# A change to a kernel

A Trainium2 kernel in raw Bass for eight cores. Each change is traced through the code before it is run; then its result is given, and at the end why.

## The inputs

From the reference program:

~~~python
kernel_name = 'mk_seq_postln_d1_jaxref_1024_4cdcf6'
def setup_inputs(seed: int = 0):
    np.random.seed(seed)
    _w = jnp.asarray
    def _L0_attn_setup():
        import jax, jax.numpy as jnp
        import numpy as np
        D_MODEL = 1024
        N_HEADS = 16
        def get_freqs(seq, n_dim):
            inv = 1.0 / 10000.0 ** (jnp.arange(0, n_dim, 2, dtype=jnp.float32) / n_dim)
            pos = jnp.arange(seq, dtype=jnp.float32)
            return pos[:, None] * inv[None, :]
        def rope(x, freq):
            xf = x.astype(jnp.float32)
            x1 = xf[..., 0::2]
            x2 = xf[..., 1::2]
            cos = jnp.cos(freq)[None, :, None, :]
            sin = jnp.sin(freq)[None, :, None, :]
            r1 = x1 * cos - x2 * sin
            r2 = x1 * sin + x2 * cos
            out = jnp.stack([r1, r2], axis=-1).reshape(x.shape)
            return out.astype(x.dtype)
        key = jax.random.key(seed)
        k1, k2, k3, k4, k5 = jax.random.split(key, 5)
        batch, seq = (2, 2048)
        x = jax.random.normal(k1, (batch, seq, D_MODEL), dtype=jnp.float16)
        scale = jnp.float16(0.02)
        qw = jax.random.normal(k2, (D_MODEL, D_MODEL), dtype=jnp.float16) * scale
        kw = jax.random.normal(k3, (D_MODEL, D_MODEL), dtype=jnp.float16) * scale
        vw = jax.random.normal(k4, (D_MODEL, D_MODEL), dtype=jnp.float16) * scale
        ow = jax.random.normal(k5, (D_MODEL, D_MODEL), dtype=jnp.float16) * scale
        return {'x': x, 'qw': qw, 'kw': kw, 'vw': vw, 'ow': ow}
    _L0_attn_in = _L0_attn_setup()
    def _L0_ffn_setup():
        import jax, jax.numpy as jnp
        import numpy as np
        H = 1024
        I = 4096
        E = 4
        LN_EPS = 1e-12
        def _layer_norm(x, gamma, beta, eps=LN_EPS):
            mu = jnp.mean(x, axis=-1, keepdims=True)
            var = jnp.mean(jnp.square(x - mu), axis=-1, keepdims=True)
            return (x - mu) * jax.lax.rsqrt(var + eps) * gamma + beta
        key = jax.random.key(seed)
        ks = jax.random.split(key, 8)
        B, S = (4, 512)
        scale = 0.02
        return {'hidden_states': jax.random.normal(ks[0], (B, S, H), jnp.float32), 'W_router': jax.random.normal(ks[1], (H, E), jnp.float32) * scale, 'W1': jax.random.normal(ks[2], (E, H, I), jnp.float32) * scale, 'b1': jax.random.normal(ks[3], (E, I), jnp.float32) * scale, 'Wo': jax.random.normal(ks[4], (I, H), jnp.float32) * scale, 'bo': jax.random.normal(ks[5], (H,), jnp.float32) * scale, 'ln_gamma': jnp.ones((H,), jnp.float32), 'ln_beta': jnp.zeros((H,), jnp.float32)}
    _L0_ffn_in = _L0_ffn_setup()
    _d = {
        "L0_attn_x": _L0_attn_in["x"],
        "L0_attn_qw": _L0_attn_in["qw"],
        "L0_attn_kw": _L0_attn_in["kw"],
        "L0_attn_vw": _L0_attn_in["vw"],
        "L0_attn_ow": _L0_attn_in["ow"],
        "L0_ffn_W_router": _L0_ffn_in["W_router"],
        "L0_ffn_W1": _L0_ffn_in["W1"],
        "L0_ffn_b1": _L0_ffn_in["b1"],
        "L0_ffn_Wo": _L0_ffn_in["Wo"],
        "L0_ffn_bo": _L0_ffn_in["bo"],
        "L0_ffn_ln_gamma": _L0_ffn_in["ln_gamma"],
        "L0_ffn_ln_beta": _L0_ffn_in["ln_beta"],
    }
    _x0 = _d["L0_attn_x"]
    _d["L0_attn_x"] = jax.random.normal(jax.random.fold_in(jax.random.key(seed), 1), (16, 2048, 1024), dtype=_x0.dtype)
    del _x0
    return _d
~~~

## The kernel

This version passes the check below. Parts that the changes do not touch are left out, as marked.

~~~python
import numpy as np
import concourse.bass as bass
import concourse.mybir as mybir
from concourse.bass_utils import run_bass_kernel_spmd
F32 = mybir.dt.float32
F16 = mybir.dt.float16
I32 = mybir.dt.int32
U8 = mybir.dt.uint8
AF = mybir.ActivationFunctionType
ALU = mybir.AluOpType
AX = mybir.AxisListType
D = 1024
S = 2048
# ... lines 14 to 16 left out
NH = 16
NCH = 8
TG = 512
NTG = S // TG
NP = NH // 2
NGR = NTG * NP
NE = 4
DFF = 4096
NIC = DFF // 128
SCALE = 1.0 / 32.0
# ... lines 27 to 30 left out
NSMALL = 3
NB = NBIG + NSMALL
# ... lines 33 to 39 stand in the diff
    def __init__(self, nc, base, lo, hi):
        self.nc, self.base, self.at, self.hi = nc, base, lo, hi
    def alloc(self, name, shape, dtype):
        per_part = int(np.prod(shape[1:])) * mybir.dt.size(dtype)
        h = self.nc.alloc_sbuf_tensor_at(name, list(shape), dtype, offset=self.base + self.at)
        self.at += (per_part + 31) // 32 * 32
        assert self.at <= self.hi, (name, self.at, self.hi)
        return h
def build():
    nc = bass.Bass("TRN2", target_bir_lowering=False)
    xT_d = nc.dram_tensor("xT", [D, T], F16, kind="ExternalInput").ap()
    xrows_d = nc.dram_tensor("xrows", [T, D], F16, kind="ExternalInput").ap()
    qw_d = nc.dram_tensor("qwq", [4, 128, NCH * 256], F16, kind="ExternalInput").ap()
    kw_d = nc.dram_tensor("kwq", [4, 128, NCH * 256], F16, kind="ExternalInput").ap()
    vw_d = nc.dram_tensor("vwh", [2, 128, NCH * 512], F16, kind="ExternalInput").ap()
    ow_d = nc.dram_tensor("oww", [D, D], F16, kind="ExternalInput").ap()
    wrb_d = nc.dram_tensor("wrb", [128, NE * D], F32, kind="ExternalInput").ap()
    w1_d = nc.dram_tensor("w1r", [NIC, 4, 128, 1024], F32, kind="ExternalInput").ap()
    b1_d = nc.dram_tensor("b1c", [128, 128], F32, kind="ExternalInput").ap()
# ... lines 59 to 66 left out
    gd_d = nc.dram_tensor("gd", [NST, 128, NIC, 2, 128], F16, kind="Internal").ap()
# ... lines 68 to 75 left out
    att_d = nc.inline_tensor(att_np.astype(np.float16), "att_c")
    id32_d = nc.inline_tensor(np.eye(128, dtype=np.float32), "id32_c")
    pp = np.arange(128, dtype=np.float32)
    parts = [("first", np.array([4.0, 3.0, 2.0, 1.0])), ("c256", 256.0 * np.arange(1, 17)),
# ... lines 80 to 89 left out
    kc_d = nc.inline_tensor(np.ascontiguousarray(kc_np), "kc_c")
    tri_np = np.concatenate([np.triu(np.ones((128, 128)), 1), np.ones((128, 128))], axis=1)
    tri_d = nc.inline_tensor(tri_np.astype(np.float16), "tri_c")
    backing = nc.alloc_sbuf_tensor("backing", [128, CAP], U8)
    base = nc.lookup_mloc(backing).addr
    RP = Region(nc, base, 0, FREE0)
# ... lines 96 to 109 stand in the diff
    RA = Region(nc, base, FREE0, E0)
    qT_s = [RA.alloc(f"qT{p}", [128, S], F16) for p in range(NP)]
    kT_s = [RA.alloc(f"kT{p}", [128, S], F16) for p in range(NP)]
    vp_s = RA.alloc("vp", [128, 16 * 1040], F16)
    RX = Region(nc, base, E0, E1)
    xts_s = RX.alloc("xts", [128, NCH * S], F16)
    rt1_s = RX.alloc("rt1", [128, 2 * TG], F32)
    RX = Region(nc, base, E1, CAP)
    wqk_s = [[RX.alloc(f"w{n}{i}", [128, NCH * 256], F16) for n in "qk"] for i in range(2)]
    wv_s = RX.alloc("wv", [128, NCH * 512], F16)
    ccs_s = RX.alloc("ccs", [128, S], F32)
    sss_s = RX.alloc("sss", [128, S], F32)
# ... lines 122 to 130 stand in the diff
    sq16a_s = nc.alloc_sbuf_tensor_at("sq16a", [128, D], F16, offset=base + RE.at)
    t32_s = RE.alloc("t32", [128, TG], F32)
# ... lines 133 to 139 stand in the diff
    X0 = RF.at
    xh_s = RF.alloc("xh", [128, NCH * SLOTS], F16)
    XL0 = RF.at
    xl_s = RF.alloc("xl", [128, NCH * SLOTS], F16)
# ... lines 144 to 147 left out
    X1 = RF.at
    w1t_s = [[RF.alloc(f"w1t{i}_{k}", [128, NE * 128], F16) for k in range(16)]
# ... lines 150 to 152 left out
    G0 = RF.at
    gf_s = [RF.alloc(f"gf{i}", [128, 256], F32) for i in range(3)]
    gst_s = [RF.alloc(f"gst{i}", [128, 512], F16) for i in range(3)]
    b1b_s = RF.alloc("b1b", [128, NB * NIC], F32)
# ... lines 157 to 162 stand in the diff
    ge_s = RR.alloc("ge", [128, NT * NE], F32)
    mx_s = RR.alloc("mx", [128, NT], F32)
    oh_s = RR.alloc("oh", [128, NT * NE], F32)
    ohh_s = RR.alloc("ohh", [128, NT * NE], F16)
    tot_s = RR.alloc("tot", [128, NT * NE], F32)
    cum_s = RR.alloc("cum", [128, NT * NE], F32)
    rk_s = RR.alloc("rk", [128, NT * NE], F32)
    wk_s = RR.alloc("wk", [128, NT * NE], F32)
    sm_s = RR.alloc("sm", [128, 256], F32)
    cmp_s = RR.alloc("cmp", [128, 64], F32)
    be_s = RR.alloc("be", [128, NB * NE], F32)
    bw_s = RR.alloc("bw", [128, NB * NE], F32)
    slotf_s = RR.alloc("slotf", [128, NT], F32)
    sloti_s = RR.alloc("sloti", [128, 3 * NT], I32)
    hl_s = RR.alloc("hl", [128, 2 * NT], F32)
    ohl_s = RR.alloc("ohl", [128, NT * 128], F16)
    eq_s = RR.alloc("eq", [128, NT * NST], F32)
    rh_s = RR.alloc("rh", [128, NT * 2 * NST], F16)
    idf_s = RR.alloc("idf", [128, 4 * NST], F32)
    b1w_s = RR.alloc("b1w", [128, NB * NIC], F32)
# ... lines 183 to 185 left out
    woh_s = RW.alloc("woh", [128, NIC * D], F16)
    wol_s = RW.alloc("wol", [128, NIC * D], F16)
    y_s = [RW.alloc(f"y{i}", [128, D], F32) for i in range(2)]
    sq16_s = RW.alloc("sq16", [128, D], F16)
    gt_s = [nc.alloc_sbuf_tensor_at(f"gt{i}", [128, NIC * 256], F16,
                                    offset=base + X1 + i * 16384) for i in range(2)]
    gam_s, bet_s = [nc.alloc_sbuf_tensor_at(n, [128, D], F32,
                                            offset=base + X1 + 32768 + i * 4096)
                    for i, n in enumerate(("gams", "bets"))]
    bo_s = nc.alloc_sbuf_tensor_at("bos", [128, D], F32, offset=base + G0)
    PA = nc.alloc_psum_tensor("PA", [128, 2048], F32)
    PB = nc.alloc_psum_tensor("PB", [128, 1024], F32)
    PC = nc.alloc_psum_tensor("PC", [128, 1024], F32)
    def sem(name):
        return nc.alloc_semaphore(name=f"sem_{name}")
    d_const = sem("d_const")
# ... lines 202 to 207 left out
    d_rc = sem("d_rc")
# ... lines 209 to 218 left out
    mx_t, mx_v, negc_v, crow_t, crow_k = (sem("mx_t"), sem("mx_v"), sem("negc_v"), sem("crow_t"),
                                          sem("crow_k"))
    sc_t, exp_s, hi_s, hi_v, lo_p, lo_v, pv_t = (
        sem("sc_t"), sem("exp_s"), sem("hi_s"), sem("hi_v"), sem("lo_p"), sem("lo_v"), sem("pv_t"))
    raw_k, rc_v, mul_v, atl_v = sem("raw_k"), sem("rc_v"), sem("mul_v"), sem("atl_v")
    ow_t, z_v, ms_s, var_v, rt_s, x1_v = (sem("ow_t"), sem("z_v"), sem("ms_s"), sem("var_v"),
# ... lines 225 to 237 left out
    def group(s, g):
        return s * NGR + g
    def n_units(g):
        return 4 * (g // NP) + 4
    def unit0(s, g):
        qg, p = g // NP, g % NP
        return s * 320 + NP * 2 * qg * (qg + 1) + p * n_units(g)
    def unit_cols(g, kt):
        return max(0, kt - 4 * (g // NP)) * 128
    def on_act(n):
        return n % 4 != 3
    def acts(n):
# ... lines 250 to 265 stand in the diff
    def bin_tiles(b):
        return [2 * b, 2 * b + 1] if b < NBIG else [NBIG + b]
    def bin_cols(b):
# ... lines 269 to 275 stand in the diff
                        in_=xT_d[:, s * S:(s + 1) * S].rearrange("(d p) t -> p d t", p=128)
                        ).then_inc(d_xts, 16)
        def wqk_load(s, qd):
            if 4 * s + qd >= 2:
                E.wait_ge(proj_t, 32 * s + 8 * (qd - 1))
            for w, src in enumerate((qw_d, kw_d)):
                E.dma_start(out=wqk_s[qd % 2][w][:], in_=src[qd]).then_inc(d_wqk[qd % 2], 16)
        def rotated_out(s, qd, w):
            n = (s * 4 + qd) * 2 + w
            E.wait_ge(rope_v, 4 * (n + 1))
            for j in range(2):
                dst = (qT_s, kT_s)[w][2 * qd + j]
                for hh in range(2):
                    for eo in range(2):
                        r = 64 * j + 32 * hh
                        E.dma_start(out=dst[64 * hh + 32 * eo:64 * hh + 32 * eo + 32, :],
                                    in_=ro_s[w][r:r + 32, eo * S:(eo + 1) * S]
                                    ).then_inc(d_ro[w], 16)
        def sums_out(s, g):
            G = group(s, g)
            E.wait_ge(raw_k, G + 1)
# ... lines 297 to 303 left out
        def recips_back(s, g):
            G = group(s, g)
# ... lines 306 to 308 left out
            E.wait_ge(d_rs, 16 * (G + 1))
            if G:
# ... lines 311 to 318 stand in the diff
                E.dma_start(out=xrow_s[t % 2][:], in_=xrows_d[t * 128:(t + 1) * 128, :]
                            ).then_inc(d_xrow[t % 2], 16)
        for s in range(NSEQ):
            if s == 0:
                xts_load(0)
            else:
                E.wait_ge(pv_t, 320 * s)
                E.wait_ge(lo_v, 80 * s)
# ... lines 327 to 329 left out
                E.wait_ge(ow_t, 16 * s)
            wqk_load(s, 0)
            E.dma_start(out=wv_s[:], in_=vw_d[0]).then_inc(d_wv, 16)
            for dst, srcp in ((ccs_s, cc_d.ap()), (sss_s, ss_d.ap())):
                E.dma_start(out=dst[:], in_=srcp).then_inc(d_cs, 16)
# ... lines 335 to 349 left out
            E.dma_start(out=ow_s[:].rearrange("p (d t) -> p d t", d=NP),
                        in_=ow_d.rearrange("(d p) t -> p d t", p=128)).then_inc(d_ow, 16)
# ... lines 352 to 364 stand in the diff
                E.wait_ge(sll_v, 2 * (k - 1))
            E.dma_start(out=stage_s[k % 2][:], in_=w1_d[k // 4, k % 4]).then_inc(d_slab[k % 2], 16)
# ... lines 367 to 375 left out
        def g_load(st):
            b = st // 2 if st < 2 * NBIG else st - NBIG
            last = (NIC - 1) * NB + b
            for i in range(3):
                n = (last - i) // 3 + 1
# ... lines 381 to 383 left out
            elif st == 1:
# ... lines 385 to 391 left out
        for k in range(NIC):
# ... lines 393 to 399 left out
            elif k == 16:
                g_load(1)
        E.wait_ge(wol_k, NIC)
        for dst, srcp in ((gam_s, gam_d), (bet_s, bet_d)):
            E.dma_start(out=dst[:], in_=srcp).then_inc(d_tail, 16)
        for st in range(2, NST):
            g_load(st)
    def pool_prog(E):
        def lows(s, g, kt):
            n = unit0(s, g) + kt
            if on_act(n):
# ... lines 411 to 420 stand in the diff
            for g in range(NGR):
                for kt in range(n_units(g)):
                    lows(s, g, kt)
                if bursts(g) is not None:
                    for tt in range(4):
                        t = s * 16 + bursts(g) * 4 + tt
# ... lines 427 to 457 left out
        E.dma_start(out=bo_s[:], in_=bo_d).then_inc(d_bo, 16)
# ... lines 459 to 480 left out
                out_scatter(st - 1)
        out_scatter(NST - 1)
# ... lines 483 to 489 stand in the diff
            if w == 0 and tg == 0:
                E.wait_ge(d_wqk[qd % 2], 32 * (2 * s + qd // 2 + 1))
            if u >= 2:
                E.wait_ge(rope_rd, u - 1)
            for dc in range(NCH):
                rhs = xts_s[:, dc * S + tg * TG:dc * S + (tg + 1) * TG]
                for eo in range(2):
                    mm = E.matmul(ps[:, eo * 512:(eo + 1) * 512],
                                  wqk_s[qd % 2][w][:, dc * 256 + eo * 128:dc * 256 + eo * 128 + 128],
                                  rhs, start=(dc == 0), stop=(dc == NCH - 1))
            mm.then_inc(proj_t, 1)
        def v_task(s, half, tt):
            u = s * 32 + half * 16 + tt
            ps = PB[:, (u % 2) * 512:(u % 2) * 512 + 512]
            if tt == 0:
                E.wait_ge(d_wv, 16 * (2 * s + half + 1))
            if u >= 2:
                E.wait_ge(vev_s, u - 1)
            for dc in range(NCH):
                mm = E.matmul(ps, xts_s[:, dc * S + tt * 128:dc * S + (tt + 1) * 128],
                              wv_s[:, dc * 512:(dc + 1) * 512],
                              start=(dc == 0), stop=(dc == NCH - 1))
            mm.then_inc(vproj_t, 1)
        def max_task(s, g, k):
            G, qg, p = group(s, g), g // NP, g % NP
            j, ch = k // (qg + 1), k % (qg + 1)
            n = unit0(s, g) + k
            q0 = qg * 512 + j * 128
# ... lines 518 to 525 stand in the diff
                              kT_s[p][r, ch * 512:ch * 512 + w], start=True, stop=(ch < qg),
                              tile_position=(64 * h, 0))
            if ch == qg:
                for h in range(2):
                    mm = E.matmul(PC[:, h * 512 + 128 * j:h * 512 + 128 * j + 128], id64_s,
                                  mskq_s, start=False, stop=True)
            mm.then_inc(mx_t, 1)
# ... lines 533 to 541 stand in the diff
        def scores(s, g, kt):
            G, qg, p = group(s, g), g // NP, g % NP
            n = unit0(s, g) + kt
            c0 = unit_cols(g, kt)
            ps = PA[:, (n % 2) * 1024:(n % 2) * 1024 + 1024]
            if n >= 2:
                E.wait_ge(exp_s, n - 1)
# ... lines 549 to 555 stand in the diff
                         qT_s[p][r, qg * 512 + c0:qg * 512 + 512], start=True, stop=False,
# ... lines 557 to 563 stand in the diff
                    mm = E.matmul(ps[:, h * 512 + c0:h * 512 + c0 + 128], id64_s, mskt_s,
                                  start=False, stop=True)
            mm.then_inc(sc_t, 1)
        def values(s, g, kt):
            G, p = group(s, g), g % NP
            n = unit0(s, g) + kt
            c0 = unit_cols(g, kt)
            if kt == 0 and G:
                E.wait_ge(raw_k, G)
            for lo in range(2):
                if on_act(n):
# ... lines 575 to 581 stand in the diff
                                  src[:, h * 512 + c0:h * 512 + 512], start=(kt == 0 and lo == 0),
                                  stop=(kt == n_units(g) - 1 and lo == 1))
            mm.then_inc(pv_t, 1)
        def values_back(s, g, i, first):
            while i < LAG and g > first:
# ... lines 587 to 611 stand in the diff
                    for tg in range(NTG):
                        qk_task(s, qd, w, tg)
                        v_task(s, qd // 2, (qd % 2) * 8 + w * 4 + tg)
            E.wait_ge(vev_s, 32 * (s + 1))
# ... lines 616 to 643 stand in the diff
        E.wait_ge(rh_v, 1)
        for t in range(NT):
            mm = E.matmul(PB[:, 0:2 * NST], ohl_s[:, t * 128:(t + 1) * 128],
                          rh_s[:, t * 2 * NST:(t + 1) * 2 * NST],
                          start=(t == 0), stop=(t == NT - 1))
        mm.then_inc(id_t, 1)
        E.wait_ge(id_v, 1)
        def bin_transposes(b):
            for st in bin_tiles(b):
                PX = (PB, PC)[st % 2]
# ... lines 654 to 656 left out
                for c in range(NCH):
                    mm = E.transpose(PX[:, c * 128:(c + 1) * 128],
                                     rows_s[st % 2][:, c * 128:(c + 1) * 128], id32_s[:])
                mm.then_inc(tr_t, 1)
# ... lines 661 to 666 left out
        for ic in range(NIC):
# ... lines 668 to 670 left out
            for b in range(NB):
                G = ic * NB + b
                c0, n = bin_cols(b)
# ... lines 674 to 680 left out
                ps = PA[:, (G % 4) * 512:(G % 4) * 512 + n]
# ... lines 682 to 684 left out
                for dc in range(NCH):
                    wh = w1t_s[ip][2 * dc][:, bass.ds(off, 128)]
                    wl = w1t_s[ip][2 * dc + 1][:, bass.ds(off, 128)]
                    xh = xTh_s[dc][:, c0:c0 + n]
                    xl = xTl_s[dc][:, c0:c0 + n]
                    E.matmul(ps, wh, xh, start=(dc == 0), stop=False)
                    E.matmul(ps, wh, xl, start=False, stop=False)
                    mm = E.matmul(ps, wl, xh, start=False, stop=(dc == NCH - 1))
                mm.then_inc(ff_t, 1)
# ... lines 694 to 700 left out
        bank = (PA[:, 0:1024], PA[:, 1024:2048], PB[:, :], PC[:, :])
        for st in range(NST):
            ps, g = bank[st % 4], gt_s[st % 2]
            if st >= 4:
                E.wait_ge(tz_v, st - 3)
            for ic in range(NIC):
# ... lines 707 to 713 left out
                for j in (0, 512):
                    E.matmul(ps[:, j:j + 512], gh, woh_s[:, ic * D + j:ic * D + j + 512],
                             start=(ic == 0), stop=False)
                for j in (0, 512):
                    E.matmul(ps[:, j:j + 512], gh, wol_s[:, ic * D + j:ic * D + j + 512],
                             start=False, stop=False)
                for j in (0, 512):
                    mm = E.matmul(ps[:, j:j + 512], gl, woh_s[:, ic * D + j:ic * D + j + 512],
                                  start=False, stop=(ic == NIC - 1))
            mm.then_inc(y_t, 1)
    def scalar_prog(E):
        E.wait_ge(k_eps, 1)
        def exps(s, g, kt):
            n = unit0(s, g) + kt
# ... lines 728 to 743 stand in the diff
            E.wait_ge(pv_t, unit0(s, g) + n_units(g))
            if G >= 3:
                E.wait_ge(mul_v, G - 2)
            E.activation(raw_s[G % 3][:], PB[0:65, :], AF.Copy).then_inc(raw_k, 1)
# ... lines 748 to 754 stand in the diff
            for half in range(2):
                for tt in range(16):
                    u = s * 32 + half * 16 + tt
                    E.wait_ge(vproj_t, u + 1)
                    E.activation(
                        vp_s[:, tt * 1040 + half * 520:tt * 1040 + half * 520 + 520]
                        .rearrange("p (h c) -> p h c", c=65)[:, :, 0:64],
                        PB[:, (u % 2) * 512:(u % 2) * 512 + 512]
                        .rearrange("p (h c) -> p h c", c=64), AF.Copy).then_inc(vev_s, 1)
            E.wait_ge(rope_v, 32 * (s + 1))
# ... lines 765 to 777 stand in the diff
                    result_out(s, g)
                    first = g + 1
                    for tt in range(4):
                        t = s * 16 + bursts(g) * 4 + tt
                        E.wait_ge(z_v, t + 1)
# ... lines 783 to 790 left out
        def w1_high(ic):
            if ic >= 2:
                E.wait_ge(ff_t, (ic - 1) * NB)
            for dc in range(NCH):
                k = ic * 4 + dc // 2
                E.wait_ge(d_slab[k % 2], 16 * (k // 2 + 1))
                E.activation(w1t_s[ic % 2][2 * dc][:],
                             stage_s[k % 2][:, dc % 2 * 512:dc % 2 * 512 + 512],
                             AF.Copy).then_inc(slh_s, 1)
        def high_rows(b):
            for st in bin_tiles(b):
                PX = (PB, PC)[st % 2]
                E.wait_ge(tr_t, st + 1)
# ... lines 804 to 810 stand in the diff
        for ic in range(NIC):
            if ic + 1 < NIC and ic:
                w1_high(ic + 1)
            for b in range(NB):
# ... lines 815 to 824 left out
                E.activation(gf_s[G % 3][:, 0:n], PA[:, (G % 4) * 512:(G % 4) * 512 + n], AF.Gelu,
                             bias=b1b_s[:, b * NIC + ic:b * NIC + ic + 1]).then_inc(gel_s, 1)
                E.wait_ge(gel_s, G + 1)
                E.activation(
                    gst_s[G % 3][:, 0:2 * n].rearrange("p (t h c) -> p t h c", h=2, c=128)[:, :, 0],
                    gf_s[G % 3][:, 0:n].rearrange("p (t c) -> p t c", c=128),
                    AF.Copy).then_inc(gh_s, 1)
# ... lines 832 to 834 left out
        for k in range(NIC):
            E.wait_ge(d_slab[k % 2], 16 * (NIC * 2 + k // 2 + 1))
            E.activation(woh_s[:, k * D:(k + 1) * D], stage_s[k % 2][:], AF.Copy).then_inc(woh_k, 1)
# ... lines 838 to 855 left out
    def route(E):
# ... lines 857 to 859 left out
            return ap.unsqueeze(1).broadcast_to([128, NT, NE])
        small = [sm_s[:, 4 * i:4 * i + 4] for i in range(40)]
# ... lines 862 to 868 stand in the diff
                r = E.scalar_tensor_tensor(junk_s[e][:], xr_s[t % 4][:], 1.0,
                                           wrb_s[:, e * D:(e + 1) * D], ALU.mult, ALU.mult,
# ... lines 871 to 878 left out
        E.tensor_tensor(te(ge_s), te(ge_s), per_e(kc("first")), ALU.mult)
# ... lines 880 to 887 left out
        E.tensor_copy(tot_s[:], PA[:, 512:640])
# ... lines 889 to 893 left out
        E.tensor_tensor(rk_s[:], PA[:, 0:128], cum_s[:], ALU.add)
        E.tensor_copy(n4, te(cum_s)[:, NT - 1, :])
        E.drain()
        E.tensor_tensor(rk_s[:], rk_s[:], tot_s[:], ALU.subtract)
# ... lines 898 to 909 left out
        E.tensor_tensor(fst, fcum, f4, ALU.subtract)
# ... lines 911 to 971 left out
        be = be_s[:].rearrange("p (b e) -> p b e", e=NE)
# ... lines 973 to 1000 left out
        for e in range(NE):
            E.tensor_tensor(b1w if e else bb, be[:, :, e].unsqueeze(2).broadcast_to([128, NB, NIC]),
                            b1_s[:, e * NIC:(e + 1) * NIC].unsqueeze(1).broadcast_to([128, NB, NIC]),
# ... lines 1004 to 1011 left out
        E.tensor_copy(a, PB[:, NST:2 * NST])
        E.drain()
        E.scalar_tensor_tensor(v, PB[:, 0:NST], 128.0, a, ALU.mult, ALU.add)
        E.drain()
        E.scalar_tensor_tensor(w, v, 0.0, kc("past"), ALU.is_equal, ALU.mult)
        E.tensor_scalar(a, v, 1.0, 0.0, ALU.subtract, ALU.max)
# ... lines 1018 to 1022 left out
        E.drain().then_inc(id_v, 1)
# ... lines 1024 to 1030 stand in the diff
            cols = slice(tg * TG, (tg + 1) * TG)
            E.wait_ge(proj_t, u + 1)
            E.tensor_tensor(both(rt1_s), ps, ccs_s[:, cols].unsqueeze(1).broadcast_to([128, 2, TG]),
                            ALU.mult)
            E.tensor_tensor(both(rt2_s), ps, sss_s[:, cols].unsqueeze(1).broadcast_to([128, 2, TG]),
# ... lines 1036 to 1040 left out
            E.tensor_tensor(ro_s[w][:, cols], rt1_s[:, 0:TG], rt2_s[:, TG:2 * TG], ALU.subtract)
            E.tensor_tensor(ro_s[w][:, S + tg * TG:S + (tg + 1) * TG], rt1_s[:, TG:2 * TG],
                            rt2_s[:, 0:TG], ALU.add).then_inc(rope_v, 1)
            E.drain()
        def max_part(s, g, k):
            qg = g // NP
            j, ch = k // (qg + 1), k % (qg + 1)
# ... lines 1048 to 1054 stand in the diff
            E.drain()
# ... lines 1056 to 1076 stand in the diff
            E.wait_ge(d_sl, 16 * (G + 1))
            if G >= 2:
                E.wait_ge(d_rs, 16 * (G - 1))
            E.reciprocal(sm_rc[G % 2][:], sm_in[G % 2][:]).then_inc(rc_v, 1)
        def normalize(s, g):
            G, p = group(s, g), g % NP
            E.wait_ge(d_bc, 16 * (G + 1))
            raw = raw_s[G % 3]
            E.tensor_tensor(t32_s[0:64, :], raw[0:64, 0:512], bc_s[:, 0:512], ALU.mult)
            E.tensor_tensor(t32_s[64:128, :], raw[0:64, 512:1024], bc_s[:, 512:1024],
                            ALU.mult).then_inc(mul_v, 1)
            E.drain()
            if g >= NP:
                E.wait_ge(ow_t, s * 16 + 4 * (g // NP))
            E.tensor_copy(athi_s[p][:], t32_s[:])
            E.drain()
            E.tensor_tensor(atlo_s[p][:], t32_s[:], athi_s[p][:], ALU.subtract).then_inc(atl_v, 1)
            E.drain()
        def residual_norm(s, k):
# ... lines 1096 to 1102 stand in the diff
                    E.wait_ge(d_x1st[t % 2], 16 * (t // 2))
                E.scalar_tensor_tensor(z[:], ps, 1.0, xrow_s[t % 2][:], ALU.mult, ALU.add,
                                       accum_out=vec_s[:, 8:9]).then_inc(z_v, 1)
                E.wait_ge(ms_s, t + 1)
                E.scalar_tensor_tensor(vec_s[:, 3:4], vec_s[:, 10:11], 1.0 / D, vec_s[:, 2:3],
                                       ALU.mult, ALU.subtract).then_inc(var_v, 1)
# ... lines 1109 to 1112 left out
                E.tensor_scalar(z[:], z[:], vec_s[:, 1:2], vec_s[:, 5:6], ALU.subtract,
                                ALU.mult).then_inc(x1_v, 1)
        for s in range(NSEQ):
            E.wait_ge(d_cs, 32 * (s + 1))
            for qd in range(4):
                for w in range(2):
                    for tg in range(NTG):
                        rotate(s, qd, w, tg)
            E.wait_ge(vev_s, 32 * (s + 1))
            E.memset(vp_s[:, :].rearrange("p (t c) -> p t c", c=1040)[:, :, 64::65],
# ... lines 1123 to 1150 stand in the diff
            if ic >= 2:
                E.wait_ge(ff_t, (ic - 1) * NB)
            for dc in range(NCH):
                E.wait_ge(slh_s, ic * NCH + dc + 1)
                E.tensor_tensor(w1t_s[ic % 2][2 * dc + 1][:],
                                stage_s[(ic * 4 + dc // 2) % 2][:, dc % 2 * 512:dc % 2 * 512 + 512],
                                w1t_s[ic % 2][2 * dc][:], ALU.subtract).then_inc(sll_v, 1)
        def low_rows(b):
            for st in bin_tiles(b):
                PX = (PB, PC)[st % 2]
                E.wait_ge(trh_s, st + 1)
                E.tensor_tensor(xl_all[:, :, st * 128:(st + 1) * 128],
                                PX[:, :].rearrange("p (d c) -> p d c", c=128),
                                xh_all[:, :, st * 128:(st + 1) * 128],
                                ALU.subtract).then_inc(trl_v, 1)
        w1_low(0)
        low_rows(0)
        for ic in range(NIC):
            if ic + 1 < NIC and ic:
                w1_low(ic + 1)
            for b in range(NB):
# ... lines 1172 to 1177 left out
                E.tensor_tensor(g2[:, :, 1],
                                gf_s[G % 3][:, 0:n].rearrange("p (t c) -> p t c", c=128),
                                g2[:, :, 0], ALU.subtract).then_inc(gl_v, 1)
# ... lines 1181 to 1183 left out
        for k in range(NIC):
            E.wait_ge(woh_k, k + 1)
            E.tensor_tensor(wol_s[:, k * D:(k + 1) * D], stage_s[k % 2][:],
                            woh_s[:, k * D:(k + 1) * D], ALU.subtract).then_inc(wol_k, 1)
        E.wait_ge(d_tail, 32)
        bank = (PA[:, 0:1024], PA[:, 1024:2048], PB[:, :], PC[:, :])
        for st in range(NST):
# ... lines 1191 to 1196 left out
            E.scalar_tensor_tensor(vec_s[:, 3:4], vec_s[:, 13:14], 1.0 / D, vec_s[:, 2:3],
                                   ALU.mult, ALU.subtract).then_inc(tvar_v, 1)
# ... lines 1199 to 1207 left out
            E.scalar_tensor_tensor(vec_s[:, 3:4], vec_s[:, 15:16], 1.0 / D, vec_s[:, 2:3],
                                   ALU.mult, ALU.subtract).then_inc(ovar_v, 1)
# ... lines 1210 to 1232 left out
def _stage_inputs(inputs):
# ... lines 1234 to 1240 left out
    b1 = np.asarray(inputs["L0_ffn_b1"])
# ... lines 1242 to 1287 left out
~~~

## The check

Each version is built for the chip and then run in the instruction-level simulator with its race detector on. The run must end, and the outputs must be finite and agree with the reference within bounds. A version can fail by a data race, a semaphore race, a deadlock, NaN or inf, wrong values, a read of memory that it has not written, or a refusal by the build. The simulator fills memory that was never written with NaN and refuses most reads of bytes that still belong to an earlier tile. The race detector takes semaphore waits and drains, with what follows from them, as order. Queue order serves between TensorE's matmuls and transposes, except in the row-tile case below; on another engine it does not order a compute instruction's write after an earlier compute instruction's read, whatever the distance. It also counts as data races, when nothing orders them, two engines on one PSUM bank and 32-partition quadrant, reads included; two matmuls from different row tiles of one tiling mode into one bank and quadrant; and two Pool instructions in which different Q7 cores both read or both write the same 16 partitions, the cores being counted from each operand's start partition. A wait on an engine's compute instruction covers its earlier compute instructions. Most reads of SBUF or PSUM bytes last written under another tensor's name are refused, padding included.

## Change 1, to the kernel above

~~~diff
--- before.py
+++ after.py
@@ -33,7 +33,7 @@
 NST = 2 * NBIG + NSMALL
 SLOTS = 128 * NST
 CAP = 205312
-FREE0 = 3456
+FREE0 = 3072
 E0 = FREE0 + 65536 + 33280
 E1 = E0 + 36864
 class Region:
@@ -96,14 +96,13 @@
     attc_s = RP.alloc("attc", [128, 640], F16)
     id16_s, id64_s, mskt_s, mskq_s, ones_s = (attc_s[:, 128 * i:128 * i + 128] for i in range(5))
     id32_s = RP.alloc("id32", [128, 128], F32)
-    b1_s = RP.alloc("b1", [128, 128], F32)
     vec_s = RP.alloc("vecs", [128, 32], F32)
     eps5_s = RP.alloc("eps5", [128, 1], F32)
     eps12_s = RP.alloc("eps12", [128, 1], F32)
     idg_s = RP.alloc("idg", [128, NST], I32)
     ids_s = RP.alloc("ids", [128, NST], I32)
     bexp_s = RP.alloc("bexp", [128, NB], I32)
-    mxc_s = RP.alloc("mxc", [128, 32], F32)
+    mxc_s = [RP.alloc(f"mxc{i}", [128, 32], F32) for i in range(2)]
     negc_s = RP.alloc("negc", [128, 8], F16)
     sm_in = [RP.alloc(f"smin{i}", [128, 8], F32) for i in range(2)]
     sm_rc = [RP.alloc(f"smrc{i}", [128, 8], F32) for i in range(2)]
@@ -122,9 +121,9 @@
     rt2_s = RX.alloc("rt2", [128, 2 * TG], F32)
     ro_s = [RX.alloc(f"ro{n}", [128, 2 * S], F16) for n in "qk"]
     RE = Region(nc, base, E0, E1)
-    e32_s = [RE.alloc(f"e32_{i}", [128, 1024], F32) for i in range(4)]
-    ehi_s = [RE.alloc(f"ehi_{i}", [128, 1024], F16) for i in range(5)]
-    elo_s = [RE.alloc(f"elo_{i}", [128, 1024], F16) for i in range(5)]
+    e32_s = [RE.alloc(f"e32_{i}", [128, 1024], F32) for i in range(3)]
+    ehi_s = [RE.alloc(f"ehi_{i}", [128, 1024], F16) for i in range(6)]
+    elo_s = [RE.alloc(f"elo_{i}", [128, 1024], F16) for i in range(6)]
     RE = Region(nc, base, E1, CAP)
     raw_s = [RE.alloc(f"raw{i}", [65, 1024], F32) for i in range(3)]
     bc_s = RE.alloc("bc", [64, 1024], F32)
@@ -133,7 +132,7 @@
     athi_s = [RE.alloc(f"athi{p}", [128, TG], F16) for p in range(NP)]
     atlo_s = [RE.alloc(f"atlo{p}", [128, TG], F16) for p in range(NP)]
     ow_s = RE.alloc("ow", [128, NP * D], F16)
-    crow_s = [RE.alloc(f"crow{i}", [65, TG], F16) for i in range(2)]
+    crow_s = [RE.alloc(f"crow{i}", [65, TG], F16) for i in range(3)]
     xrow_s = [RE.alloc(f"xrow{i}", [128, D], F16) for i in range(2)]
     z_s = [RE.alloc(f"z{i}", [128, D], F32) for i in range(2)]
     RF = Region(nc, base, FREE0, CAP)
@@ -157,6 +156,7 @@
     RR = Region(nc, base, XL0, X1)
     wrb_s = RR.alloc("wrbs", [128, NE * D], F32)
     junk_s = [RR.alloc(f"junk{e}", [128, D], F32) for e in range(NE)]
+    b1_s = RR.alloc("b1", [128, 128], F32)
     kc_s = RR.alloc("kc", [128, kc_np.shape[1]], F32)
     tri_s = RR.alloc("tri", [128, 256], F16)
     lg_s = RR.alloc("lg", [128, NT * NE], F32)
@@ -250,16 +250,23 @@
         return n + 1 - (n + 1) // 4
     def both(t):
         return t[:, :].rearrange("p (h c) -> p h c", h=2)
+    TASKS = [(g, k) for g in range(NGR) for k in range(n_units(g))]
+    def done_tasks(g, i):
+        qg, m = g // NP, g % NP * n_units(g) + i
+        return min(320, unit0(0, g) + i + 4 * qg + 8 + m // (8 * (qg + 1)))
     def tasks(g, i):
-        if g + 1 == NGR:
-            return range(0)
-        nt, nu = n_units(g + 1), n_units(g) - 2
-        return range(i * nt // nu, (i + 1) * nt // nu) if i < nu else range(0)
+        return TASKS[done_tasks(g, i):done_tasks(g, i + 1)]
+    def ready(g, i, after):
+        m = unit0(0, g) + i - after
+        if m < 0:
+            return []
+        gg, k = TASKS[m]
+        return [a for a, b in tasks(gg, k) if b == n_units(a) - 1]
     def bursts(g):
         if g == NGR - 1:
             return NTG - 1
-        return g // NP - 1 if g % NP == 0 and g else None
-    LAG = 3
+        return g // NP - 1 if g % NP == 1 and g > NP else None
+    LAG = 4
     def kc(name):
         o, n = KO[name]
         return kc_s[:, o:o + n]
@@ -269,7 +276,7 @@
         return (256 * b, 256) if b < NBIG else (256 * NBIG + 128 * (b - NBIG), 128)
     NG = NIC * NB
     def sync_prog(E):
-        for dst, srcp in ((attc_s, att_d.ap()), (id32_s, id32_d.ap()), (b1_s, b1_d)):
+        for dst, srcp in ((attc_s, att_d.ap()), (id32_s, id32_d.ap())):
             E.dma_start(out=dst[:], in_=srcp).then_inc(d_const, 16)
         def xts_load(s):
             E.dma_start(out=xts_s[:].rearrange("p (d t) -> p d t", d=NCH),
@@ -311,8 +318,8 @@
                 E.wait_ge(mul_v, G)
             E.dma_start(out=bc_s[:], in_=rec_d[G % 2:G % 2 + 1, :].broadcast_to([64, 1024])
                         ).then_inc(d_bc, 16)
-        def residual_rows(s, k):
-            for tt in range(4):
+        def residual_rows(s, k, half):
+            for tt in (2 * half, 2 * half + 1):
                 t = s * 16 + 4 * k + tt
                 if t >= 2:
                     E.wait_ge(z_v, t - 1)
@@ -352,13 +359,17 @@
             for g in range(NGR):
                 sums_out(s, g)
                 recips_back(s, g)
-                if g % NP == NP - 1:
-                    residual_rows(s, g // NP)
+                if g % NP == 6:
+                    residual_rows(s, g // NP, 0)
+                elif g == NGR - 1:
+                    residual_rows(s, NTG - 1, 1)
+                elif g % NP == 0 and g:
+                    residual_rows(s, g // NP - 1, 1)
         for i in range(2):
             E.wait_ge(d_x1st[i], 16 * 8 * NSEQ)
         E.wait_ge(ow_t, 16 * NSEQ)
         E.wait_ge(z_v, 16 * NSEQ)
-        for dst, srcp in ((wrb_s, wrb_d), (kc_s, kc_d.ap()), (tri_s, tri_d.ap())):
+        for dst, srcp in ((wrb_s, wrb_d), (b1_s, b1_d), (kc_s, kc_d.ap()), (tri_s, tri_d.ap())):
             E.dma_start(out=dst[:], in_=srcp).then_inc(d_rc, 16)
         def w1_load(k):
             if k >= 2:
@@ -411,10 +422,10 @@
                 c0 = unit_cols(g, kt)
                 E.wait_ge(exp_s, n + 1)
                 E.wait_ge(hi_s, acts(n))
-                if n >= 5:
-                    E.wait_ge(pv_t, n - 4)
-                E.tensor_tensor(both(elo_s[n % 5])[:, :, c0:512], both(e32_s[n % 4])[:, :, c0:512],
-                                both(ehi_s[n % 5])[:, :, c0:512], ALU.subtract).then_inc(lo_p, 1)
+                if n >= 6:
+                    E.wait_ge(pv_t, n - 5)
+                E.tensor_tensor(both(elo_s[n % 6])[:, :, c0:512], both(e32_s[n % 3])[:, :, c0:512],
+                                both(ehi_s[n % 6])[:, :, c0:512], ALU.subtract).then_inc(lo_p, 1)
         for s in range(NSEQ):
             E.wait_ge(vproj_t, 32 * (s + 1))
             E.wait_ge(rope_v, 32 * (s + 1))
@@ -483,7 +494,7 @@
         for i in range(2):
             E.wait_ge(d_out[i], 16 * ((NST - i + 1) // 2))
     def tensor_prog(E):
-        E.wait_ge(d_const, 16 * 3)
+        E.wait_ge(d_const, 16 * 2)
         def qk_task(s, qd, w, tg):
             u = s * 32 + qd * 8 + w * 4 + tg
             ps = PA[:, (u % 2) * 1024:(u % 2) * 1024 + 1024]
@@ -518,8 +529,6 @@
             w = 512 if ch < qg else 128 * (j + 1)
             if n:
                 E.wait_ge(mx_v, n)
-            if k == 0:
-                E.wait_ge(crow_k, G)
             for h in range(2):
                 r = slice(64 * h, 64 * h + 64)
                 mm = E.matmul(PC[:, h * 512:h * 512 + w], qT_s[p][r, q0:q0 + 128],
@@ -533,9 +542,11 @@
         def shift_rows(s, g):
             G = group(s, g)
             E.wait_ge(negc_v, G + 1)
+            if G:
+                E.wait_ge(crow_k, 2 * G)
             for h in range(2):
                 for j in range(4):
-                    mm = E.matmul(PC[64 * h:64 * h + 1, 128 * j:128 * j + 128],
+                    mm = E.matmul(PB[96:97, 512 * h + 128 * j:512 * h + 128 * j + 128],
                                   negc_s[:, 4 * h + j:4 * h + j + 1], id16_s,
                                   start=True, stop=True)
             mm.then_inc(crow_t, 1)
@@ -549,7 +560,7 @@
                 if on_act(n - 2):
                     E.wait_ge(hi_s, acts(n - 2))
             if kt == 0:
-                E.wait_ge(crow_k, G + 1)
+                E.wait_ge(crow_k, 2 * (G + 1))
             for h in range(2):
                 r = slice(64 * h, 64 * h + 64)
                 E.matmul(ps[:, h * 512 + c0:h * 512 + 512], kT_s[p][r, kt * 128:(kt + 1) * 128],
@@ -557,7 +568,7 @@
                          tile_position=(64 * h, 0))
             for h in range(2):
                 mm = E.matmul(ps[:, h * 512 + c0:h * 512 + 512], ones_s[64 * h:64 * h + 1, :],
-                              crow_s[G % 2][64 * h:64 * h + 1, c0:512], start=False,
+                              crow_s[G % 3][64 * h:64 * h + 1, c0:512], start=False,
                               stop=(kt < 4 * qg), tile_position=(64 * h, 0))
             if kt >= 4 * qg:
                 for h in range(2):
@@ -575,7 +586,7 @@
                     E.wait_ge(lo_p if lo else hi_s, acts(n))
                 else:
                     E.wait_ge(lo_v if lo else hi_v, (n + 1) // 4)
-                src = (elo_s if lo else ehi_s)[n % 5]
+                src = (elo_s if lo else ehi_s)[n % 6]
                 for h in range(2):
                     v0 = kt * 1040 + 65 * (2 * p + h)
                     mm = E.matmul(PB[0:65, h * 512 + c0:h * 512 + 512], vp_s[:, v0:v0 + 65],
@@ -587,25 +598,47 @@
                 g, i = g - 1, i + n_units(g - 1)
             if i >= LAG:
                 values(s, g, i - LAG)
-        def output_rows(s, k):
-            E.wait_ge(atl_v, group(s, NP * (k + 1)))
+        def output_part(tt, ps, pairs):
+            for c in pairs:
+                for lo in range(2):
+                    at = (atlo_s if lo else athi_s)[c][:, tt * 128:(tt + 1) * 128]
+                    for jg in range(2):
+                        mm = E.matmul(ps[:, jg * 512:(jg + 1) * 512], at,
+                                      ow_s[:, c * D + jg * 512:c * D + (jg + 1) * 512],
+                                      start=(c == 0 and lo == 0), stop=(c == NP - 1 and lo == 1))
+            return mm
+        def output_rows(s, g, k, first):
+            last = unit0(s, g) + n_units(g)
+            t = s * 16 + 4 * k
+            early = NP if k < NTG - 1 else NP - 2
+            E.wait_ge(atl_v, group(s, NP * k) + early)
             E.wait_ge(d_ow, 16 * (s + 1))
-            for tt in range(4):
-                ps = (PA[:, 0:1024], PA[:, 1024:2048], PC[:, :], PB[:, :])[tt]
-                if tt == 3:
-                    E.wait_ge(raw_k, group(s, NGR if k == NTG - 1 else NP * (k + 1) + 1))
-                for c in range(NP):
-                    for lo in range(2):
-                        at = (atlo_s if lo else athi_s)[c][:, tt * 128:(tt + 1) * 128]
-                        for jg in range(2):
-                            mm = E.matmul(ps[:, jg * 512:(jg + 1) * 512], at,
-                                          ow_s[:, c * D + jg * 512:c * D + (jg + 1) * 512],
-                                          start=(c == 0 and lo == 0),
-                                          stop=(c == NP - 1 and lo == 1))
+            E.wait_ge(mx_v, s * 320 + done_tasks(g, n_units(g)))
+            mm = output_part(0, PC, range(early))
+            if k < NTG - 1:
                 mm.then_inc(ow_t, 1)
+            for i in range(n_units(g), n_units(g) + LAG):
+                values_back(s, g, i, first)
+            E.wait_ge(exp_s, last)
+            E.wait_ge(hi_s, acts(last - 1))
+            if k < NTG - 1:
+                output_part(1, PA[:, 0:1024], range(NP)).then_inc(ow_t, 1)
+                output_part(2, PA[:, 1024:2048], range(NP)).then_inc(ow_t, 1)
+                E.wait_ge(z_v, t + 1)
+                output_part(3, PC, range(NP)).then_inc(ow_t, 1)
+                E.wait_ge(z_v, t + 3)
+            else:
+                output_part(1, PA[:, 0:1024], range(early))
+                output_part(2, PA[:, 1024:2048], range(early))
+                E.wait_ge(raw_k, group(s, g) + 1)
+                output_part(3, PB, range(early))
+                E.wait_ge(atl_v, group(s, g) + 1)
+                for tt, ps in enumerate((PC[:, :], PA[:, 0:1024], PA[:, 1024:2048], PB[:, :])):
+                    output_part(tt, ps, range(early, NP)).then_inc(ow_t, 1)
         for s in range(NSEQ):
             if s > 0:
                 E.wait_ge(z_v, 16 * s)
+                E.wait_ge(raw_k, NGR * s)
             E.wait_ge(d_xts, 16 * (s + 1))
             for qd in range(4):
                 for w in range(2):
@@ -616,28 +649,28 @@
             E.wait_ge(vone_v, s + 1)
             for w in range(2):
                 E.wait_ge(d_ro[w], 16 * 32 * (s + 1))
-            for k in range(n_units(0)):
-                max_task(s, 0, k)
-            shift_rows(s, 0)
+            for g in range(2):
+                for k in range(n_units(g)):
+                    max_task(s, g, k)
+                shift_rows(s, g)
             first = 0
             for g in range(NGR):
                 nu = n_units(g)
                 for i in range(nu):
                     scores(s, g, i)
+                    for a in ready(g, i, 2):
+                        shift_rows(s, a)
                     values_back(s, g, i, first)
-                    for k in tasks(g, i):
-                        max_task(s, g + 1, k)
-                    if i == nu - 2 and g + 1 < NGR:
-                        shift_rows(s, g + 1)
+                    if g == first and i == 0 and g:
+                        E.wait_ge(z_v, s * 16 + 4 * bursts(g - 1) + 4)
+                    for a, k in tasks(g, i):
+                        max_task(s, a, k)
                 if bursts(g) is not None:
-                    for i in range(nu, nu + LAG):
-                        values_back(s, g, i, first)
-                    output_rows(s, bursts(g))
+                    output_rows(s, g, bursts(g), first)
                     first = g + 1
-                    E.wait_ge(z_v, s * 16 + 4 * bursts(g) + 4)
         E.wait_ge(oh_v, 1)
         E.wait_ge(z_v, 16 * NSEQ)
-        E.wait_ge(d_rc, 48)
+        E.wait_ge(d_rc, 64)
         E.matmul(PA[:, 0:128], tri_s[:, 0:128], ohh_s[:], start=True, stop=True)
         E.matmul(PA[:, 512:640], tri_s[:, 128:256], ohh_s[:], start=True,
                  stop=True).then_inc(rank_t, 1)
@@ -728,16 +761,16 @@
             c0 = unit_cols(g, kt)
             ps = both(PA[:, (n % 2) * 1024:(n % 2) * 1024 + 1024])[:, :, c0:512]
             E.wait_ge(sc_t, n + 1)
-            if n >= 4:
-                if on_act(n - 4):
-                    E.wait_ge(lo_p, acts(n - 4))
+            if n >= 3:
+                if on_act(n - 3):
+                    E.wait_ge(lo_p, acts(n - 3))
                 else:
-                    E.wait_ge(lo_v, (n - 3) // 4)
-            E.activation(both(e32_s[n % 4])[:, :, c0:512], ps, AF.Exp, scale=SCALE).then_inc(exp_s, 1)
+                    E.wait_ge(lo_v, (n - 2) // 4)
+            E.activation(both(e32_s[n % 3])[:, :, c0:512], ps, AF.Exp, scale=SCALE).then_inc(exp_s, 1)
             if on_act(n):
-                if n >= 5:
-                    E.wait_ge(pv_t, n - 4)
-                E.activation(both(ehi_s[n % 5])[:, :, c0:512], ps, AF.Exp,
+                if n >= 6:
+                    E.wait_ge(pv_t, n - 5)
+                E.activation(both(ehi_s[n % 6])[:, :, c0:512], ps, AF.Exp,
                              scale=SCALE).then_inc(hi_s, 1)
         def result_out(s, g):
             G = group(s, g)
@@ -748,7 +781,9 @@
         def shift_out(s, g):
             G = group(s, g)
             E.wait_ge(crow_t, G + 1)
-            E.activation(crow_s[G % 2][:], PC[0:65, 0:512], AF.Copy).then_inc(crow_k, 1)
+            for h in range(2):
+                E.activation(crow_s[G % 3][64 * h:64 * h + 1, :],
+                             PB[96:97, 512 * h:512 * h + 512], AF.Copy).then_inc(crow_k, 1)
         for s in range(NSEQ):
             if s > 0:
                 E.wait_ge(pv_t, 320 * s)
@@ -765,13 +800,14 @@
             for w in range(2):
                 E.wait_ge(d_ro[w], 16 * 32 * (s + 1))
             shift_out(s, 0)
+            shift_out(s, 1)
             first = 0
             for g in range(NGR):
                 nu = n_units(g)
                 for i in range(nu):
-                    if i == nu - 1 and g + 1 < NGR:
-                        shift_out(s, g + 1)
                     exps(s, g, i)
+                    for a in ready(g, i, 3):
+                        shift_out(s, a)
                     if i == LAG - 1 and g > first:
                         result_out(s, g - 1)
                 if bursts(g) is not None:
@@ -804,7 +840,7 @@
                 E.activation(xh_all[:, :, st * 128:(st + 1) * 128],
                              PX[:, :].rearrange("p (d c) -> p d c", c=128),
                              AF.Copy).then_inc(trh_s, 1)
-        E.wait_ge(d_rc, 48)
+        E.wait_ge(d_rc, 64)
         w1_high(0)
         E.wait_ge(lg_v, NT)
         high_rows(0)
@@ -862,7 +898,7 @@
         (n4, f4, r4, key, rank, top, fcum, fst, bpos, c4, q4, qcum, qst, u4, d4, f256, a256,
          delta) = small[:18]
         one = sm_s[:, 200:208]
-        E.wait_ge(d_rc, 48)
+        E.wait_ge(d_rc, 64)
         for t in range(NT):
             E.wait_ge(d_xr[t % 4], 16 * (t // 4 + 1))
             for e in range(NE):
@@ -1024,7 +1060,7 @@
     def vector_prog(E):
         E.memset(eps5_s[:], LN_EPS_OUT)
         E.memset(eps12_s[:], LN_EPS_IN).then_inc(k_eps, 1)
-        E.wait_ge(d_const, 16 * 3)
+        E.wait_ge(d_const, 16 * 2)
         def rotate(s, qd, w, tg):
             u = s * 32 + qd * 8 + w * 4 + tg
             ps = both(PA[:, (u % 2) * 1024:(u % 2) * 1024 + 1024])
@@ -1048,7 +1084,7 @@
             w = 512 if ch < qg else 128 * (j + 1)
             n = unit0(s, g) + k
             E.wait_ge(mx_t, n + 1)
-            E.tensor_reduce(mxc_s[:].rearrange("p (h j c) -> p h j c", h=2, j=4)[:, :, j, ch],
+            E.tensor_reduce(mxc_s[g % 2][:].rearrange("p (h j c) -> p h j c", h=2, j=4)[:, :, j, ch],
                             both(PC)[:, :, 0:w], AX.X, ALU.max).then_inc(mx_v, 1)
         def max_all(s, g):
             G = group(s, g)
@@ -1056,21 +1092,21 @@
             if G:
                 E.wait_ge(crow_t, G)
             E.tensor_reduce(negc_s[:].rearrange("p (h j) -> p h j", h=2),
-                            mxc_s[:].rearrange("p (h j c) -> p h j c", h=2, j=4)[:, :, :, 0:g // NP + 1],
+                            mxc_s[g % 2][:].rearrange("p (h j c) -> p h j c", h=2, j=4)[:, :, :, 0:g // NP + 1],
                             AX.X, ALU.max, negate=True).then_inc(negc_v, 1)
             E.drain()
         def halves(s, g, kt):
             n = unit0(s, g) + kt
             if not on_act(n):
                 c0 = unit_cols(g, kt)
-                hi = both(ehi_s[n % 5])[:, :, c0:512]
-                e = both(e32_s[n % 4])[:, :, c0:512]
+                hi = both(ehi_s[n % 6])[:, :, c0:512]
+                e = both(e32_s[n % 3])[:, :, c0:512]
                 E.wait_ge(exp_s, n + 1)
-                if n >= 5:
-                    E.wait_ge(pv_t, n - 4)
+                if n >= 6:
+                    E.wait_ge(pv_t, n - 5)
                 E.tensor_copy(hi, e).then_inc(hi_v, 1)
                 E.wait_ge(hi_v, (n + 1) // 4)
-                E.tensor_tensor(both(elo_s[n % 5])[:, :, c0:512], e, hi,
+                E.tensor_tensor(both(elo_s[n % 6])[:, :, c0:512], e, hi,
                                 ALU.subtract).then_inc(lo_v, 1)
         def reciprocals(s, g):
             G = group(s, g)
@@ -1096,7 +1132,7 @@
             for tt in range(4):
                 t = s * 16 + k * 4 + tt
                 z = z_s[t % 2]
-                ps = (PA[:, 0:1024], PA[:, 1024:2048], PC[:, :], PB[:, :])[tt]
+                ps = (PC[:, :], PA[:, 0:1024], PA[:, 1024:2048], PC[:, :] if k < NTG - 1 else PB[:, :])[tt]
                 E.wait_ge(ow_t, t + 1)
                 E.wait_ge(d_xrow[t % 2], 16 * (t // 2 + 1))
                 if t >= 2:
@@ -1123,28 +1159,27 @@
                      1.0).then_inc(vone_v, 1)
             for w in range(2):
                 E.wait_ge(d_ro[w], 16 * 32 * (s + 1))
-            for k in range(n_units(0)):
-                max_part(s, 0, k)
-            max_all(s, 0)
+            for g in range(2):
+                for k in range(n_units(g)):
+                    max_part(s, g, k)
+                max_all(s, g)
             for g in range(NGR):
                 nu = n_units(g)
                 for i in range(nu):
-                    if i == nu - 2 and g + 1 < NGR:
-                        max_all(s, g + 1)
                     halves(s, g, i)
-                    for k in tasks(g, i):
-                        max_part(s, g + 1, k)
+                    for a, k in tasks(g, i):
+                        max_part(s, a, k)
+                        if k == n_units(a) - 1:
+                            max_all(s, a)
                 if g:
                     reciprocals(s, g - 1)
-                if g >= 2 and (g - 1) % NP:
+                if g >= 2:
                     normalize(s, g - 2)
+                if g == NGR - 1:
+                    reciprocals(s, g)
+                    normalize(s, g - 1)
+                    normalize(s, g)
                 if bursts(g) is not None:
-                    if g == NGR - 1:
-                        reciprocals(s, g)
-                        normalize(s, g - 1)
-                        normalize(s, g)
-                    else:
-                        normalize(s, g - 1)
                     residual_norm(s, bursts(g))
         route(E)
         def w1_low(ic):
~~~

### Trace

1. Hunks in order.
- FREE0 3456→3072; b1 leaves RP, mxc doubles.
- e32 goes to 3 slots, ehi/elo to 6, crow to 3; xrow and z move up.
- b1 enters RR.
- TASKS, done_tasks, tasks, ready; bursts after groups 9, 17, 25, 31; LAG 4.
- Sync: d_const gets 2 DMAs, d_rc gets 4; residual_rows in halves.
- Pool, ACT, DVE: modulo and wait changes for e32/ehi/elo.
- PE: shift rows go to PB[96:97]; crow_k doubles; output_rows split; z_v waits moved.
- ACT: shift_out as two one-row copies at `ready(g, i, 3)`.
- DVE: max_all after a group's last part; normalize always `g - 2`; new residual banks.

2. Space, near its limit. E1 = 3072+65536+33280+36864 = 138752; CAP−E1 = 66560. RE: raw 12288, bc 4096, t32 2048 (sq16a sits on it), athi 8192, atlo 8192, ow 16384, crow 3072, xrow 4096, z 8192. Sum 66560, an exact fit; the assertion is `<=`. E0..E1: 3·4096+12·2048 = 36864, also exact. RP loses 512 and gains 128, so a passing total at most 3456 becomes at most 3072. RR grows by 512; its total cannot be formed, as kc's width and NBIG are left out.

3. Task schedule. done_tasks(0,0) = 8, matching groups 0 and 1 (4 units each) done up front. At the end of qg 0, group 7, i=4: m=32, 28+4+8+4 = 44; done_tasks(8,0) = 32+4+8 = 44, continuous. Last: capped at 320. Does a group's row arrive in time? Group 8: V=32, n=8. At U=28, done_tasks at position 29 is 29+8+29//8=3 → 40, so its last task is at U=28, shift_rows after scores 30, shift_out after exp 31, scores 32 needs `crow_k >= 2*(G+1)`. Just before use, in time. Inside qg, the lead is n+4 to n+7, so the last task is at V−5 or earlier. Group 31 finishes well before unit 304. In time everywhere.

4. Can this deadlock? PE shift_rows(a) waits negc_v from DVE at U_a, whose halves need exp U_a; PE stands at U_a+2 by then. max_all(a+1) waits `crow_t, G`: shift_rows(a) comes two positions after a's last task, and groups finish at least three positions apart. shift_rows(a) waits crow_k 2G: shift_out(a−1) stands three positions after its last task, hence not later. Up front: groups 0 and 1 have two shift_outs before the ACT loop. No cycle.

5. PB[96:97]. Is it a bank conflict with the open value sums in PB[0:65]? The values cover partitions 0 to 64, quadrants 0 to 2; row 96 is quadrant 3. The Trainium skill's PSUM page says a `start` clears only the written quadrants, ⌈65/32⌉·32 = 96 partitions, and that different quadrants of one bank may be accessed together. So neither the sums nor ACT's raw copy is touched. Operand legality: output start 96 is a column tile named by the skill's TensorE page (0/32/64/96), with one column. Both ACT reads start at 96 with one partition, writing rows 0 and 64. WAR: `E.wait_ge(crow_k, 2 * G)`. Before the first: vev_s drains PB. The full-height PB use in the last burst comes after scores that waited for every crow_k.

6. crow rows 1..63 are no longer written; scores reads only `64 * h:64 * h + 1`. Slot G%3: shift_out(a) runs at unit V−5 at the earliest, in group a−2, after ACT waited sc_t there, so group a−3's reads are over. Both copies count before scores.

7. Three e32 slots: exp n waits lo of n−3. n=6: unit 3 is DVE's, (6−2)//4 = 1, right. n=5: unit 2 is Pool's, acts(2)=3, right. The DVE lo wait also covers its copy. ehi/elo: `pv_t, n - 5` means unit n−6 consumed. Values trail by 4, so at a group's last unit n PE has issued values to n−4; enough. No stall.

8. Values and raw. At (g,3) PE issues the last values of g−1; ACT's result_out(g−1) follows exp (g,3). values(g,0) comes at position 4, waiting raw_k G. With n=4 that is (g+1,0), still after. result_out(g−1) needs mul_v through group g−4, normalized at the end of g−2. Holds.

9. Burst at g=9, k=0. atl_v ≥ 8: DVE's normalize(7) ends group 9. mx_v ≥ all issued tasks, so PC is free. After the flush, exp_s and hi_s free PA. Tile 3 reuses PC after z_v ≥ 1; z_v ≥ 3 frees PA before scores(10,0); z_v ≥ 4 stands before the first max task at (10,0). DVE reads PC, PA0, PA1, PC in the same order. ACT's flush wait on pv_t is met after PE's output part, which does not depend on it. normalize(8), overwriting athi, waits ow_t ≥ 4 at the end of group 10.

10. Burst at g=31: atl_v ≥ 30 needs normalize(29), which precedes reciprocals(31). Tile 0 opens in PC and stays open; only PB values run between. Tile 3 takes PB after raw_k. Pairs 6 and 7 close after atl_v 32. No second `start` hits an open bank. Next sequence waits z_v and raw_k.

11. Sync. At g=8, rows t=2 wait z_v ≥ 1, reached in group 9's burst. Does that burst need sync? reciprocals(8) needs sums_out(8), already issued; normalize(7) needs recips_back(7); rows 0 and 1 were loaded at g=6. recips_back(8) waits mul_v ≥ 8, before residual work on DVE. At g=30, t=28 and 29 need z_v 27 and 28, long done. After recips_back(31), t=30 needs z_v ≥ 29. No cycle. xrow refill is behind z_v.

12. sq16a shares t32's bytes. ACT squares after z_v, DVE waits ms_s before any later normalize, and t32 is rewritten whole before its read. mxc and negc: max_all drains, and negc waits crow_t.

13. b1_s is loaded beside wrb, after ow_t, z_v and the x1 stores; route waits d_rc 64 = four DMAs; xl overwrites it only in low_rows, later on DVE. The printed d_const waits are 32 for two DMAs. Parts of Pool's program are left out.

14. Forecast: no fault found. The riskiest access is the shift row in PB[96:97] beside the open value accumulation; quadrant separation and `E.wait_ge(crow_k, 2 * G)` close it. Residual risk: RR's unsummed total, left-out waits, and the builder's view of start partition 96.

Verdict before the run: it passes the check (chance of passing: 80 in 100).

### Result

The version passed the check. It also gave the right result on a Trainium2 chip.

## Why change 1 passed

A near version failed with a semaphore race:

~~~text
SemaphoreRace: Activation (I-67037) waits for semaphore $117 sem_d_rc >= 48, which can be met by SP (I-1119) (incremented it to 16), SP (I-1120) (incremented it to 32), SP (I-1121) (incremented it to 48) and also by SP (I-1120) (incremented it to 32), SP (I-1121) (incremented it to 48), SP (I-1122) (incremented it to 64): on hardware the wait may pass after either.
~~~

From that version to this one:

~~~diff
--- before.py
+++ after.py
@@ -671,5 +671,5 @@
         E.wait_ge(oh_v, 1)
         E.wait_ge(z_v, 16 * NSEQ)
-        E.wait_ge(d_rc, 48)
+        E.wait_ge(d_rc, 64)
         E.matmul(PA[:, 0:128], tri_s[:, 0:128], ohh_s[:], start=True, stop=True)
         E.matmul(PA[:, 512:640], tri_s[:, 128:256], ohh_s[:], start=True,
@@ -841,5 +841,5 @@
                              PX[:, :].rearrange("p (d c) -> p d c", c=128),
                              AF.Copy).then_inc(trh_s, 1)
-        E.wait_ge(d_rc, 48)
+        E.wait_ge(d_rc, 64)
         w1_high(0)
         E.wait_ge(lg_v, NT)
@@ -899,5 +899,5 @@
          delta) = small[:18]
         one = sm_s[:, 200:208]
-        E.wait_ge(d_rc, 48)
+        E.wait_ge(d_rc, 64)
         for t in range(NT):
             E.wait_ge(d_xr[t % 4], 16 * (t // 4 + 1))
~~~

The near version broke at a count outside the attention loop. `b1_s` moves from the constant loads into the `d_rc` loop, which now starts four DMAs: `wrb_s`, `b1_s`, `kc_s` and `tri_s`. Each ends with `.then_inc(d_rc, 16)`, so all four have landed only at 64.

The near version kept `E.wait_ge(d_rc, 48)` in the PE program, the ACT program and `route`. Its message names an Activation wait that increments I-1119, I-1120 and I-1121 can meet, and equally I-1120, I-1121 and I-1122. These are likely the four loads in loop order. At 48 at least one load may still be missing, and nothing says which. That is the message's rule. The Trainium skill's DMA page supports it: transfers finish independently, and a count shared by transfers in flight does not show which bytes landed.

Only the ACT wait is named. The other two had the same form, so the same fault in `route` is likely; not run apart. PE next reads `tri_s`, and `route` reads `wrb_s`, the `kc` constants and `b1_s`.

With `E.wait_ge(d_rc, 64)` every increment is needed, so no other set of DMAs can satisfy the wait. In the kernel before the change, three DMAs made 48 the full total, and that protected the same lines. This version also passed on the chip.

The trace in hindsight. The forecast was right. Step 13 reached the point the near version failed on, "d_rc 64 = four DMAs", but only for `route`; the PE and ACT waits were not checked.

Step 6 is false in "in group a−2": for groups 2 and up the copy always falls in group a−1. Group 15 starts at unit 88, its `shift_out` follows unit 83, and group 14 spans 80 to 87. Its conclusion stands.

Step 10 is false in "only PB values run between": the early parts of tiles 1 and 2 in PA and tile 3 in PB run there too. None starts in PC.

The result settles the doubts about RR's total and start partition 96. Steps 12 and 13 leaned partly on left-out lines.

To carry over. When a load moves into a loop of DMAs that share one semaphore, recount the full total and check the wait on every engine, since a wait below the total can be met by different sets of the transfers while they are in flight together, unless those it does not count are ordered after the wait or after those it counts.
